# A change to a kernel

A Trainium2 kernel in raw Bass. Each change is traced through the code before it is run; then its result is given, and at the end why.

## The inputs

From the reference program:

~~~python
kernel_name = 'mk_lm_tower_d1_tok_ids512_r4_9d927a'
~~~

The reference program's inputs, by name, type and shape:

~~~text
x: int32 [2, 2048]
L0_tok_weight: float32 [64, 128]
L0_tok_end_ids: int32 [2]
L0_attn_Wq: float32 [8, 16]
L0_attn_Wk: float32 [8, 16]
L0_attn_Wv: float32 [8, 16, 16]
L0_attn_Wm: float32 [128, 128]
L0_ffn_ln_g: float32 [128]
L0_ffn_ln_b: float32 [128]
L0_ffn_w_r: float32 [8, 128]
L0_ffn_b_r: float32 [8]
L0_ffn_W1: float32 [8, 128, 512]
L0_ffn_b1: float32 [8, 512]
L0_ffn_W2: float32 [8, 512, 128]
L0_ffn_b2: float32 [8, 128]
~~~

## The kernel

This version passes the check below. Parts that the changes do not touch are left out, as marked.

~~~python
from contextlib import ExitStack
import numpy as np
import concourse.bass as bass
from concourse import mybir
F32 = mybir.dt.float32
F32R = mybir.dt.float32r
BF16 = mybir.dt.bfloat16
I32 = mybir.dt.int32
ALU = mybir.AluOpType
ACT = mybir.ActivationFunctionType
AX = mybir.AxisListType
P = 128
B, T, D = 2, 2048, 128
SYM = 64
STATES = 3
CLS = STATES * SYM
ROWS = B * CLS
NT = ROWS // P
H, HD = 8, 16
HA = HD + 1
LOW = 32
KR = LOW + B * H
E, DH = 8, 512
FT = DH // P
J = T // P
EPS = 1e-5
HALF = 64
PAIRS = H // 2
ABSENT = 1e18
BANK = 512
UNITS = NT * PAIRS
GR = LOW + E
def build(nc, x, weight, end_ids, columns, wv, wm, b_r, w1, ffn_columns, w2, out):
    ctx = ExitStack()
    with ctx:
        def sb(name, shape, dt=F32):
            return ctx.enter_context(nc.sbuf_tensor(name, shape, dt))
        def sem(name):
            return ctx.enter_context(nc.semaphore(name))
        ps = ctx.enter_context(nc.psum_tensor("ps", [P, 8, BANK], F32))
# ... lines 41 to 46 left out
        wv_diag = sb("wv_diag", [P, D])
# ... lines 48 to 57 left out
        w2_lo = sb("w2_lo", [P, E, FT, D], F32R)
        ident = sb("ident", [P, P])
        ident_b = sb("ident_b", [B * J, B * J], BF16)
        pick = sb("pick", [KR, B * H], F32R)
        mixed_pick = sb("mixed_pick", [KR, H, P], F32R)
        iota_part = sb("iota_part", [P, 1])
        iota_row = sb("iota_row", [P, SYM], BF16)
        iota_code = sb("iota_code", [P, B * STATES])
# ... lines 66 to 69 left out
        before = sb("before", [P, E, E])
# ... lines 71 to 85 left out
        total_none = sb("total_none", [B, P])
        carry_row = sb("carry_row", [B, P + 1])
        carry = sb("carry", [P, B])
        count_row = sb("count_row", [B * STATES, SYM])
        is_absent = sb("is_absent", [B * STATES, SYM])
        penalty = sb("penalty", [B * STATES, STATES, SYM], BF16)
        count = sb("count", [P, B * STATES])
# ... lines 93 to 97 left out
        mv = sb("mv", [P, NT, 2])
        var = sb("var", [P, 2, NT])
        rstd = sb("rstd", [P, 2, NT])
        xn = sb("xn", [P, 2, D])
        xn_t = sb("xn_t", [P, 2 * P])
        h0 = sb("h0", [P, NT, D])
        u_h0 = sb("u_h0", [P, NT, D])
        q_cols = sb("q_cols", [P, H])
        k_cols = sb("k_cols", [P, 3, B, H])
        keys_hl = sb("keys_hl", [KR, CLS], F32R)
        neg_q = sb("neg_q", [P, NT, H])
        v_aug = sb("v_aug", [P, STATES, PAIRS, 2, HA])
        v_cnt = sb("v_cnt", [P, B, STATES, PAIRS, HALF])
        RING = 4
        dist = sb("dist", [P, RING, STATES, 2, SYM])
        iota_sym = (dist[:].rearrange("p r s m c -> p (r s m c)")[:, 0:SYM * B * J // 2].bitcast(BF16)
                    .rearrange("p (c t) -> p c t", c=SYM))
        near = sb("near", [P, UNITS, 2])
        shift = sb("shift", [P, UNITS, 2])
        prob_t = sb("prob_t", [P, RING, STATES, P])
        hot_sym = (prob_t[:].rearrange("p r s q -> p (r s q)")[:, 0:SYM * B * J // 2].bitcast(BF16)
                   .rearrange("p (c t) -> p c t", c=SYM))
        rden = sb("rden", [P, NT, PAIRS, 2])
        o_sb = sb("o_sb", [P, 2, 2 * P])
        heads = sb("heads", [P, NT, PAIRS, 2, HD])
        heads_t = sb("heads_t", [P, NT, P])
        h1 = sb("h1", [P, NT, D])
# ... lines 125 to 148 left out
        base = w1_flat[:, 2 * FT * ROWS:2 * FT * ROWS + ROWS].rearrange("p (t d) -> p t d", t=NT)
# ... lines 150 to 169 left out
        select_ready = sem("select_ready")
        diag_ready = sem("diag_ready")
        aug_zero = sem("aug_zero")
        small_ident = sem("small_ident")
        mixed_ready = sem("mixed_ready")
        gather_ready = sem("gather_ready")
        h0_done = sem("h0_done")
        h0_ready = sem("h0_ready")
        var_ready = sem("var_ready")
        rstd_ready = sem("rstd_ready")
        var3_ready = sem("var3_ready")
        rstd3_ready = sem("rstd3_ready")
        xn_ready = sem("xn_ready")
        xnt_done = sem("xnt_done")
        xnt_ready = sem("xnt_ready")
        qk_cols = sem("qk_cols")
        q_done = sem("q_done")
        v_done = sem("v_done")
        negq_ready = sem("negq_ready")
# ... lines 189 to 194 left out
        countrow_ready = sem("countrow_ready")
        penalty_ready = sem("penalty_ready")
        keyrow_done = sem("keyrow_done")
        key_split = sem("key_split")
        count_done = sem("count_done")
# ... lines 200 to 205 left out
        dist_ready = sem("dist_ready")
        near_ready = sem("near_ready")
        prob_ready = sem("prob_ready")
        pt_done = sem("pt_done")
        pt_act = sem("pt_act")
        pt_dve = sem("pt_dve")
        o_done = sem("o_done")
        o_taken = sem("o_taken")
        oback_done = sem("oback_done")
        headst_done = sem("headst_done")
        headst_ready = sem("headst_ready")
        heads_ready = sem("heads_ready")
        att_done = sem("att_done")
        att_read = sem("att_read")
# ... lines 220 to 226 left out
        logit_done = sem("logit_done")
        logit_read = sem("logit_read")
# ... lines 229 to 255 left out
        BK_H0, BK_XNT, BK_QV, BK_CNT, BK_CHAIN, BK_PT = 4, 5, 6, 7, 3, 4
        O_BANKS = (7, 2)
        ROUTE_BANKS = (3, 4, 5)
        KB = 2
        EARLY_W2 = 5
        QCOL = 2 * P
        TILE_COLS = (slice(0, P), slice(P, 2 * P), slice(HALF, HALF + P))
        PARTS = (((0, 0, P),), ((0, 0, HALF), (1, HALF, P)), ((1, 0, P),))
        HOT_STEPS = NT * J // 4
        Y_GROUPS = B * J // 2
        OUTPUTS = [(0, 1), (1, 1)] + [(g, 2) for g in range(2, Y_GROUPS - 2, 2)] + [(Y_GROUPS - 2, 1), (Y_GROUPS - 1, 1)]
        SMALL = 3
        def by_act(unit):
            return unit in (0, 2, 3, 5, 6, 8, 9, 10)
        def acts_before(unit):
            return len([k for k in range(unit) if by_act(k)])
        def pt_taken(eng, unit):
            if by_act(unit):
                eng.wait_ge(pt_act, acts_before(unit) + 1)
            else:
                eng.wait_ge(pt_dve, unit - acts_before(unit) + 1)
# ... lines 277 to 295 left out
        def _(pool):
            n = 0
            def step(ins):
                nonlocal n
                n += 1
                ins.then_inc(pool_step, 1)
            def settle():
                pool.wait_ge(pool_step, n)
            G = nc.gpsimd
            step(G.memset(ident[:], 0.0))
            step(G.memset(head_mask[:], 1.0))
            settle()
            G.affine_select(out=ident[:], in_=ident[:], compare_op=ALU.not_equal, fill=1.0,
                            base=0, pattern=[[-1, P]], channel_multiplier=1).then_inc(ident_ready, 1)
            G.iota(iota_part[:], pattern=[[0, 1]], base=0, channel_multiplier=1,
                   allow_small_or_imprecise_dtypes=True).then_inc(ident_ready, 1)
            G.iota(iota_row[:], pattern=[[1, SYM]], base=0, channel_multiplier=0,
                   allow_small_or_imprecise_dtypes=True).then_inc(iota_ready, 1)
            step(G.affine_select(out=head_mask[:], in_=head_mask[:], compare_op=ALU.is_ge, fill=0.0,
                                 base=0, pattern=[[-HD, H]], channel_multiplier=1))
# ... lines 316 to 335 left out
                settle()
            G.affine_select(out=before[:], in_=before[:], compare_op=ALU.is_gt, fill=0.0, base=0,
                            pattern=[[1, E], [-1, E]], channel_multiplier=0).then_inc(select_ready, 1)
            G.memset(v_aug[:], 0.0).then_inc(aug_zero, 1)
            G.memset(v_cnt[:], 0.0).then_inc(aug_zero, 1)
            G.memset(gate[:], 0.0).then_inc(gate_zero, 1)
            pool.wait_ge(var_ready, 1)
            G.tensor_tensor(rstd[:, 1, 0:2], var[:, 1, 0:2], neg_half[:, 0:2], ALU.pow).then_inc(rstd_ready, 1)
            def low_w1(e):
                pool.wait_ge(w1_hi_ready, e + 1)
                G.tensor_tensor(w1_lo[:, e], w1_f[:, e], w1_hi[:, e].bitcast(F32), ALU.subtract).then_inc(w1_lo_ready, 1)
            def low_w2(e):
                pool.wait_ge(w2_hi_ready, e + 1)
                G.tensor_tensor(w2_lo[:, e], w2_f[:, e], w2_hi[:, e].bitcast(F32), ALU.subtract).then_inc(w2_lo_ready, 1)
            def roots(i):
                for k in (1, 0):
                    pool.wait_ge(var3_ready, 2 * i + 2 - k)
                    G.tensor_tensor(rstd3[:, i, k:k + 1], var3[:, i, k:k + 1], neg_half[:, 0:1],
                                    ALU.pow).then_inc(rstd3_ready, 1)
# ... lines 355 to 367 left out
            def sum_up(e):
                pool.wait_ge(term_ready, e + 1)
                if e == 0:
                    pool.wait_ge(baset_ready, 1)
                else:
                    pool.wait_ge(acc_ready, e)
                G.tensor_tensor(acc, acc, term[:, e % 2], ALU.add).then_inc(acc_ready, 1)
# ... lines 375 to 387 left out
        def _(act):
# ... lines 389 to 397 left out
            def high_w1(e):
                act.wait_ge(w1_in[e // 2], 16)
                nc.scalar.activation(w1_hi[:, e], w1_f[:, e], ACT.Copy).then_inc(w1_hi_ready, 1)
            def high_w2(e):
                act.wait_ge(w2_in[e // 2], 32)
                nc.scalar.activation(w2_hi[:, e], w2_f[:, e], ACT.Copy).then_inc(w2_hi_ready, 1)
            def squares(unit):
                i, k = unit // PAIRS, unit % PAIRS
                act.wait_ge(kb_done, unit + 1)
                if unit >= RING:
                    act.wait_ge(pt_done, unit - RING + 1)
                for m in range(2):
                    h = 2 * k + m
                    nc.scalar.activation(dist[:, unit % RING, :, m],
                                         ps[:, unit % KB, m * CLS:(m + 1) * CLS].rearrange("p (s c) -> p s c", s=STATES),
                                         ACT.Square, bias=neg_q[:, i, h:h + 1]).then_inc(dist_ready, 1)
            def exps(unit):
                act.wait_ge(near_ready, unit + 1)
                for m in range(2):
                    d = dist[:, unit % RING, :, m]
                    nc.scalar.activation(d, d, ACT.Exp, scale=-1.0 / HD ** 0.5,
                                         bias=shift[:, unit, m:m + 1]).then_inc(prob_ready, 1)
            def take(unit):
                if by_act(unit):
                    act.wait_ge(pt_done, unit + 1)
                    if unit >= RING:
                        act.wait_ge(o_done, unit - RING + 1)
                    nc.scalar.activation(prob_t[:, unit % RING], ps[:, BK_PT + unit % 3, 0:STATES * P]
                                         .rearrange("p (s q) -> p s q", s=STATES), ACT.Copy).then_inc(pt_act, 1)
            for e in range(E):
                high_w1(e)
            act.wait_ge(negq_ready, 1)
            squares(0)
            squares(1)
            for unit in range(UNITS):
                if unit + 2 < UNITS:
                    squares(unit + 2)
                exps(unit)
                if unit >= 1:
                    take(unit - 1)
                if unit >= 4 and unit < 4 + EARLY_W2:
                    high_w2(unit - 4)
            take(UNITS - 1)
            act.wait_ge(shifted_ready, 1)
            nc.scalar.activation(e_exp[:], shifted[:], ACT.Exp).then_inc(gexp_ready, 1)
            nc.scalar.activation(warm2[:], iota_part[:], ACT.Gelu)
            act.wait_ge(small_in, 16 * SMALL)
            def take_gates(e):
                act.wait_ge(gateb_done, e + 1)
                if e >= 2:
                    act.wait_ge(term_ready, e - 1)
                nc.scalar.activation(gate_bc[:, e % 2], ps[:, 6, 0:ROWS], ACT.Copy).then_inc(gateb_ready, 1)
# ... lines 450 to 473 left out
        def _(dve):
            n = 0
            def step(ins):
                nonlocal n
                n += 1
                ins.then_inc(dve_step, 1)
            def settle():
                dve.wait_ge(dve_step, n)
            V = nc.vector
# ... lines 483 to 517 left out
            def moments(src, i, st, m):
                step(V.bn_stats(st[:, i], src))
                settle()
                step(V.bn_aggr(m[:, i], st[:, i]))
                settle()
# ... lines 523 to 547 left out
            def hot_symbols(b):
                half = slice(b * J, (b + 1) * J)
                V.tensor_tensor(hot_sym[:, :, half], x_b[:, half].unsqueeze(1).to_broadcast([P, SYM, J]),
                                iota_sym[:, :, half], ALU.is_equal).then_inc(hot_ready, 1)
# ... lines 552 to 558 left out
            dve.wait_ge(mask_ready, 1)
            V.tensor_scalar(q_cols[:], head_mask[:], wq_col, None, ALU.mult).then_inc(qk_cols, 1)
            V.memset(k_cols[:, 1], 0.0).then_inc(qk_cols, 1)
            for g in (0, 2):
                V.tensor_scalar(k_cols[:, g], head_mask[:].unsqueeze(1).to_broadcast([P, B, H]), wk_col,
                                None, ALU.mult).then_inc(qk_cols, 1)
            dve.wait_ge(wv_in, 16)
            V.tensor_tensor(wv_diag[:].rearrange("p (h e) -> p h e", h=H), wv_rows[:].unsqueeze(1).to_broadcast([P, H, HD]),
                            head_mask[:].unsqueeze(2).to_broadcast([P, H, HD]), ALU.mult).then_inc(diag_ready, 1)
            dve.wait_ge(xnt_done, 1)
            V.tensor_copy(xn_t[:], ps[:, BK_XNT, 0:2 * P]).then_inc(xnt_ready, 1)
            V.tensor_copy(pick[0:LOW], ident[0:LOW, 0:B * H]).then_inc(small_ident, 1)
            V.tensor_copy(pick[LOW:KR], ident[LOW:KR, LOW:KR]).then_inc(small_ident, 1)
            dve.wait_ge(select_ready, 1)
            dve.wait_ge(countrow_done, 1)
            V.tensor_copy(count_row[:], ps[0:B * STATES, BK_CNT, 192:192 + SYM]).then_inc(countrow_ready, 1)
            dve.wait_ge(countrow_ready, 1)
            step(V.tensor_scalar(is_absent[:], count_row[:], 0.0, None, ALU.is_equal))
            settle()
            pens = [B * STATES, STATES, SYM]
            V.tensor_tensor(penalty[:], is_absent[:].unsqueeze(1).to_broadcast(pens),
                            state_absent[:].unsqueeze(2).to_broadcast(pens), ALU.mult).then_inc(penalty_ready, 1)
            dve.wait_ge(keyrow_done, 1)
            V.tensor_copy(keys_hl[:], ps[0:KR, BK_CHAIN, 0:CLS]).then_inc(key_split, 1)
            dve.wait_ge(key_split, 1)
            V.tensor_tensor(keys_hl[LOW:KR], ps[LOW:KR, BK_CHAIN, 0:CLS], keys_hl[LOW:KR].bitcast(F32),
                            ALU.subtract).then_inc(key_split, 1)
            dve.wait_ge(q_done, 1)
            V.tensor_scalar(neg_q[:].rearrange("p t h -> p (t h)"), ps[:, BK_XNT, QCOL:QCOL + NT * H], -1.0, None,
                            ALU.mult).then_inc(negq_ready, 1)
            dve.wait_ge(count_done, 1)
            V.tensor_copy(count[:], ps[:, BK_CNT, 256:256 + B * STATES]).then_inc(count_ready, 1)
            def values_in():
                dve.wait_ge(aug_zero, 2)
                for par in range(2):
                    half = slice(par * HALF, (par + 1) * HALF)
                    dve.wait_ge(v_done, par + 1)
                    step(V.memset(v_aug[half, :, :, par, HD:HA], 1.0))
                    for st in range(STATES):
                        step(V.tensor_copy(v_aug[half, st, :, par, 0:HD],
                                           ps[half, BK_QV, st * D:(st + 1) * D]
                                           .rearrange("p (k m e) -> p k m e", k=PAIRS, m=2)[:, :, par]))
            def pick_by_batch():
                for a, z, c in ((0, LOW, 0), (LOW, KR, LOW)):
                    V.tensor_copy(mixed_pick[a:z].rearrange("k h (b p) -> k b h p", b=B),
                                  ident[a:z, c:c + B * H].rearrange("k (b h) -> k b h", b=B).unsqueeze(3)
                                  .to_broadcast([z - a, B, H, HALF])).then_inc(mixed_ready, 1)
                V.tensor_copy(ident_b[:], ident[0:B * J, 0:B * J]).then_inc(mixed_ready, 1)
            def weigh_values(b):
                if b == 0:
                    dve.wait_ge(count_ready, 1)
                    settle()
                for st in range(STATES):
                    c = b * STATES + st
                    V.tensor_scalar(v_cnt[:, b, st, :, 0:2 * HA], v_aug[:, st].rearrange("p k m e -> p k (m e)"),
                                    count[:, c:c + 1], None, ALU.mult).then_inc(v_ready, 1)
                if b == 0:
                    dve.wait_ge(clsrow_done, 1)
                    V.tensor_copy(cls_row[:], ps[0:B * J, BK_CNT, 384:512]).then_inc(clsrow_ready, 1)
            def rest_of_rows():
                step(V.bn_stats(stats[:, 2], h0[:, 2]))
                settle()
                step(V.bn_aggr(mv[:, 2], stats[:, 2]))
                settle()
                V.tensor_scalar(var[:, 0], mv[:, :, 1], EPS, None, ALU.add).then_inc(var_ready, 1)
                for t, a, z, first in ((0, 0, P, 0), (1, 0, HALF, P), (1, HALF, P, -HALF), (2, 0, P, HALF)):
                    step(V.tensor_scalar(hot_id[a:z, t:t + 1], iota_part[a:z], float(first), None, ALU.add))
            def residual_base(i):
                if i == 0:
                    dve.wait_ge(rstd_ready, 2)
                step(V.tensor_scalar(u_h0[:, i], h0[:, i], mv[:, i, 0:1], rstd[:, 0, i:i + 1], ALU.subtract, ALU.mult))
                settle()
                step(V.tensor_tensor(u_h0[:, i], u_h0[:, i], h0[:, i], ALU.add))
            def nearest(unit):
                dve.wait_ge(dist_ready, 2 * (unit + 1))
                step(V.tensor_reduce(near[:, unit], dist[:, unit % RING].rearrange("p s m c -> p m s c"), AX.XY, ALU.min))
                settle()
                V.tensor_scalar(shift[:, unit], near[:, unit], 1.0 / HD ** 0.5, None, ALU.mult).then_inc(near_ready, 1)
            def take(unit):
                if not by_act(unit):
                    dve.wait_ge(pt_done, unit + 1)
                    if unit >= RING:
                        dve.wait_ge(o_done, unit - RING + 1)
                    V.tensor_copy(prob_t[:, unit % RING], ps[:, BK_PT + unit % 3, 0:STATES * P]
                                  .rearrange("p (s q) -> p s q", s=STATES)).then_inc(pt_dve, 1)
            def take_values(i):
                dve.wait_ge(o_done, PAIRS * (i + 1))
                V.tensor_copy(o_sb[:, i % 2], ps[:, O_BANKS[i % 2], 0:2 * P]).then_inc(o_taken, 1)
            def normalise_heads(i):
                dve.wait_ge(oback_done, i + 1)
                o = (ps[:, BK_CHAIN, 0:2 * P].rearrange("p (k c) -> p k c", k=PAIRS)[:, :, 0:2 * HA]
                     .rearrange("p k (m e) -> p k m e", m=2))
                step(V.reciprocal(rden[:, i], o[:, :, :, HD]))
                settle()
                V.tensor_tensor(heads[:, i], o[:, :, :, 0:HD], rden[:, i].unsqueeze(3).to_broadcast([P, PAIRS, 2, HD]),
                                ALU.mult).then_inc(heads_ready, 1)
            def turn_heads(i):
                dve.wait_ge(headst_done, i + 1)
                V.tensor_copy(heads_t[:, i], ps[:, BK_CHAIN, 2 * P:3 * P]).then_inc(headst_ready, 1)
            def residual(i):
                dve.wait_ge(att_done, i + 1)
                V.tensor_tensor(h1[:, i], ps[:, BK_CHAIN, 3 * P:4 * P], u_h0[:, i], ALU.add).then_inc(att_read, 1)
                dve.wait_ge(att_read, i + 1)
                moments(h1[:, i], i, stats3, mv3)
                V.tensor_scalar(var3[:, i, 1:2], mv3[:, i, 1:2], 1.0 + EPS, EPS * EPS, ALU.mult, ALU.add).then_inc(var3_ready, 1)
                V.tensor_scalar(var3[:, i, 0:1], mv3[:, i, 1:2], EPS, None, ALU.add).then_inc(var3_ready, 1)
            def double_norm(i):
                dve.wait_ge(rstd3_ready, 2 * i + 1)
                V.tensor_scalar(hn[:, i], h1[:, i], mv3[:, i, 0:1], rstd3[:, i, 1:2], ALU.subtract, ALU.mult).then_inc(hn_ready, 1)
            def take_rows(i):
                c = slice(i * P, (i + 1) * P)
                dve.wait_ge(hnt_done, i + 1)
                V.tensor_scalar(hn_t[:, c], ps[:, ROUTE_BANKS[i], 0:P], g_col, b_col, ALU.mult,
                                ALU.add).then_inc(hnt_ready, 1)
            def split_rows(i):
                c = slice(i * P, (i + 1) * P)
                dve.wait_ge(hnt_ready, i + 1)
                V.tensor_copy(hn_hi[:, c], hn_t[:, c]).then_inc(hn_split, 1)
                dve.wait_ge(hn_split, 2 * i + 1)
                V.tensor_tensor(hn_lo[:, c], hn_t[:, c], hn_hi[:, c].bitcast(F32), ALU.subtract).then_inc(hn_split, 1)
            def read_logits(i):
                dve.wait_ge(logit_done, i + 1)
                V.tensor_tensor(logit[:, i], ps[:, ROUTE_BANKS[i], P:P + E], br_row[:], ALU.add).then_inc(logit_read, 1)
            def base_rows(i):
                dve.wait_ge(rstd3_ready, 2 * i + 2)
                step(V.tensor_scalar(w_ln[:, i], h1[:, i], mv3[:, i, 0:1], rstd3[:, i, 0:1], ALU.subtract, ALU.mult))
                settle()
                V.tensor_tensor(base[:, i], h1[:, i], w_ln[:, i], ALU.add).then_inc(base_ready, 1)
            pick_by_batch()
            dve.wait_ge(small_in, 16 * SMALL)
            for unit in range(UNITS):
                i, k = unit // PAIRS - 1, unit % PAIRS
                if unit != 1:
                    nearest(unit)
                if i >= 0 and k == 2:
                    normalise_heads(i)
                if i >= 0 and k == 3:
                    residual(i)
                if unit == 9:
# ... lines 698 to 705 left out
                if unit == 2:
                    weigh_values(1)
                    rest_of_rows()
                if 3 <= unit < 3 + NT:
                    residual_base(unit - 3)
                if i >= 0 and k == 1:
                    take_values(i)
                if i >= 0 and k == 2:
                    turn_heads(i)
                if i >= 0 and k == 3:
# ... lines 716 to 718 left out
                if unit == 9:
                    read_logits(0)
            take(UNITS - 1)
            take_values(2)
            normalise_heads(2)
            take_rows(1)
            turn_heads(2)
# ... lines 726 to 761 left out
            def low_half(e, f):
                k = e * FT + f
                dve.wait_ge(hi_ready, k + 1)
                if e >= 2:
                    dve.wait_ge(down_done, k - 2 * FT + 1)
                V.tensor_tensor(hid_lo[:, e % 2, f], hid[:, e % 2, f], hid_hi[:, e % 2, f].bitcast(F32),
                                ALU.subtract).then_inc(lo_ready, 1)
            def weigh(e, rows=slice(0, ROWS)):
                dve.wait_ge(down_done, FT * (e + 1))
                dve.wait_ge(gateb_ready, e + 1)
                if e >= 2:
                    dve.wait_ge(acc_ready, e - 1)
                V.scalar_tensor_tensor(out=term[:, e % 2, rows], in0=ps[:, 4 + e % 2, rows],
                                       scalar=b2_col[:, e:e + 1], in1=gate_bc[:, e % 2, rows],
                                       op0=ALU.add, op1=ALU.mult).then_inc(term_ready, 1)
            def one_hot(g):
                t, j = g // (J // 4), g % (J // 4) * 4
                dve.wait_ge(bc_done, g + 1)
                V.tensor_scalar(hot[:, t, j:j + 4], ps[:, 7, :].rearrange("p (j t) -> p j t", j=4),
                                hot_id[:, t:t + 1], None, ALU.is_equal).then_inc(hot_out, 1)
# ... lines 782 to 816 left out
        def _(pe):
            M = nc.tensor.matmul
# ... lines 819 to 846 left out
            M(ps[0:KR, BK_CHAIN, 0:CLS], batch_sel[:].rearrange("k g b h -> k (g b h)"),
              penalty[:].rearrange("k s c -> k (s c)"), start=False, stop=True).then_inc(keyrow_done, 1)
            for i in range(NT):
                mm = M(ps[:, BK_XNT, QCOL + i * H:QCOL + (i + 1) * H], xn_t[:, TILE_COLS[i]], q_cols[:], start=True, stop=True)
            mm.then_inc(q_done, 1)
            pe.wait_ge(countrow_ready, 1)
            for k in range(2):
                mm = M(ps[k * HALF:(k + 1) * HALF, BK_CNT, 256:256 + B * STATES], count_row[:],
                       ident[0:B * STATES, 0:B * STATES], start=True, stop=True)
            mm.then_inc(count_done, 1)
            def values(par):
                pe.wait_ge(diag_ready, 1)
                for st in range(STATES):
                    mm = M(ps[par * HALF:(par + 1) * HALF, BK_QV, st * D:(st + 1) * D],
                           xn_t[:, st * SYM:(st + 1) * SYM], wv_diag[:], start=True, stop=True)
                mm.then_inc(v_done, 1)
            def keys(unit):
                i, k = unit // PAIRS, unit % PAIRS
                if unit >= KB:
                    pe.wait_ge(dist_ready, 2 * (unit - KB + 1))
                if unit == PAIRS:
                    pe.wait_ge(mixed_ready, 3)
                for m in range(2):
                    h = 2 * k + m
                    row = i // 2 * H + h
                    sel = mixed_pick[:, h] if i == 1 else pick[:, row:row + 1].to_broadcast([KR, P])
                    mm = M(ps[:, unit % KB, m * CLS:(m + 1) * CLS], sel, keys_hl[:], start=True, stop=True)
                mm.then_inc(kb_done, 1)
            def turn_probs(unit):
                pe.wait_ge(prob_ready, 2 * (unit + 1))
                if unit == 2:
                    pe.wait_ge(v_ready, 1)
                if unit >= 3:
                    pt_taken(pe, unit - 3)
                for st in range(STATES):
                    mm = nc.tensor.transpose(ps[:, BK_PT + unit % 3, st * P:(st + 1) * P],
                                             dist[:, unit % RING, st].rearrange("p m c -> p (m c)"), ident[:])
                mm.then_inc(pt_done, 1)
            def weighted(unit):
                i, k = unit // PAIRS, unit % PAIRS
                pt_taken(pe, unit)
                if unit == 0:
                    pe.wait_ge(clsrow_ready, 1)
                pe.wait_ge(v_ready, STATES if i == 0 else B * STATES)
                if k == 0 and i >= 2:
                    pe.wait_ge(o_taken, i - 1)
                base, col = k % 2 * HALF, k // 2 * P
                for b, a, z in PARTS[i]:
                    for st in range(STATES):
                        mm = M(ps[base:base + HALF, O_BANKS[i % 2], col + a:col + z], v_cnt[:, b, st, k],
                               prob_t[:, unit % RING, st, a:z], start=(st == 0), stop=(st == STATES - 1))
                mm.then_inc(o_done, 1)
            def turn_values(i):
                pe.wait_ge(o_taken, i + 1)
                if i == 0:
                    pe.wait_ge(key_split, 2)
                elif i == 1:
                    pe.wait_ge(logit_read, 1)
                else:
                    pe.wait_ge(att_read, i)
                for c in range(2):
                    mm = nc.tensor.transpose(ps[:, BK_CHAIN, c * P:(c + 1) * P], o_sb[:, i % 2, c * P:(c + 1) * P], ident[:])
                mm.then_inc(oback_done, 1)
            def turn_back(i):
                pe.wait_ge(heads_ready, i + 1)
                nc.tensor.transpose(ps[:, BK_CHAIN, 2 * P:3 * P], heads[:, i].rearrange("p k m d -> p (k m d)"),
                                    ident[:]).then_inc(headst_done, 1)
            def output(i):
                pe.wait_ge(headst_ready, i + 1)
                if i == 0:
                    pe.wait_ge(small_in, 16 * SMALL)
                M(ps[:, BK_CHAIN, 3 * P:4 * P], heads_t[:, i], wm_sb[:], start=True, stop=True).then_inc(att_done, 1)
            def turn_rows(i):
                pe.wait_ge(hn_ready, i + 1)
                if i == 0:
                    pe.wait_ge(att_read, 1)
                nc.tensor.transpose(ps[:, ROUTE_BANKS[i], 0:P], hn[:, i], ident[:]).then_inc(hnt_done, 1)
            def route(i):
                pe.wait_ge(hnt_ready, i + 1)
                M(ps[:, ROUTE_BANKS[i], P:P + E], hn_t[:, i * P:(i + 1) * P], wr_t, start=True, stop=True).then_inc(logit_done, 1)
            pe.wait_ge(small_ident, 2)
            pe.wait_ge(key_split, 2)
            keys(0)
            keys(1)
            values(0)
            values(1)
            pe.wait_ge(count_ready, 1)
            nc.tensor.transpose(ps[0:B * J, BK_CNT, 384:512], cls[:].rearrange("p b j -> p (b j)"),
                                ident[:]).then_inc(clsrow_done, 1)
            keys(2)
            for unit in range(UNITS):
                i, k = unit // PAIRS - 1, unit % PAIRS
                if i >= 0 and k == 2:
                    turn_values(i)
                if i >= 0 and k == 3:
                    output(i)
                if unit >= 2:
# ... lines 944 to 953 left out
            weighted(UNITS - 2)
            weighted(UNITS - 1)
            turn_rows(1)
            turn_values(2)
            turn_back(2)
            route(1)
            output(2)
            def up(e, f, rows=slice(0, ROWS)):
                k = e * FT + f
                pe.wait_ge(w1_lo_ready, e + 1)
                if k >= 4:
                    pe.wait_ge(gelu_ready, k - 3)
                dst = ps[:, k % 4, rows]
                c = slice(f * P, (f + 1) * P)
                M(dst, w1_hi[:, e, c], hn_hi[:, rows], start=True, stop=False)
                M(dst, w1_hi[:, e, c], hn_lo[:, rows], start=False, stop=False)
                return M(dst, w1_lo[:, e, c], hn_hi[:, rows], start=False, stop=True)
# ... lines 971 to 980 left out
            def gates(e):
                if e >= 1:
                    pe.wait_ge(gateb_ready, e)
                else:
                    pe.wait_ge(baset_ready, 1)
                M(ps[:, 6, 0:ROWS], pick[0:GR, e:e + 1].to_broadcast([GR, P]), gates_hl[:], start=True,
                  stop=True).then_inc(gateb_done, 1)
# ... lines 988 to 1013 left out
            def turn_base():
                pe.wait_ge(gate_split, 2)
                pe.wait_ge(base_ready, NT)
                for i in range(NT):
                    mm = nc.tensor.transpose(ps[:, 6, i * P:(i + 1) * P], base[:, i], ident[:])
                mm.then_inc(baset_done, 1)
            def turn_gates():
                pe.wait_ge(gate_ready, 1)
                for i in range(NT):
                    nc.tensor.transpose(ps[0:GR, 6, i * P:(i + 1) * P], gate[:, i].rearrange("p g e -> p (g e)"),
                                        ident[:]).then_inc(gatet_done, 1)
# ... lines 1025 to 1068 left out
def kernel(**inputs):
# ... lines 1070 to 1087 left out
    for name, a in laid.items():
        a = np.ascontiguousarray(a)
        arrays[f"in_{name}"] = a
        args.append(nc.dram_tensor(f"in_{name}", a.shape, mybir.dt.from_np(a.dtype), kind="ExternalInput").ap())
    args.append(nc.dram_tensor("out_y", (B, T, D), F32, kind="ExternalOutput").ap())
# ... lines 1093 to 1096 left out
~~~

## The check

Each version is built for the chip and then run in the instruction-level simulator with its race detector on. The run must end, and the outputs must be finite and agree with the reference within bounds. A version can fail by a data race, a semaphore race, a deadlock, NaN or inf, wrong values, a read of memory that it has not written, or a refusal by the build. The simulator fills memory that was never written with NaN and refuses most reads of bytes that still belong to an earlier tile.

## Change 1, to the kernel above

~~~diff
--- before.py
+++ after.py
@@ -58,8 +58,8 @@
         w2_lo = sb("w2_lo", [P, E, FT, D], F32R)
         ident = sb("ident", [P, P])
         ident_b = sb("ident_b", [B * J, B * J], BF16)
-        pick = sb("pick", [KR, B * H], F32R)
-        mixed_pick = sb("mixed_pick", [KR, H, P], F32R)
+        pick = sb("pick", [P, B * H], F32R)
+        mixed_pick = sb("mixed_pick", [P, H, P], F32R)
         iota_part = sb("iota_part", [P, 1])
         iota_row = sb("iota_row", [P, SYM], BF16)
         iota_code = sb("iota_code", [P, B * STATES])
@@ -86,7 +86,7 @@
         total_none = sb("total_none", [B, P])
         carry_row = sb("carry_row", [B, P + 1])
         carry = sb("carry", [P, B])
-        count_row = sb("count_row", [B * STATES, SYM])
+        count_row = sb("count_row", [B * STATES, 2, SYM])
         is_absent = sb("is_absent", [B * STATES, SYM])
         penalty = sb("penalty", [B * STATES, STATES, SYM], BF16)
         count = sb("count", [P, B * STATES])
@@ -100,25 +100,26 @@
         rstd = sb("rstd", [P, 2, NT])
         xn = sb("xn", [P, 2, D])
         xn_t = sb("xn_t", [P, 2 * P])
+        xn_twice = sb("xn_twice", [P, STATES, 2, SYM])
         h0 = sb("h0", [P, NT, D])
         u_h0 = sb("u_h0", [P, NT, D])
         q_cols = sb("q_cols", [P, H])
         k_cols = sb("k_cols", [P, 3, B, H])
-        keys_hl = sb("keys_hl", [KR, CLS], F32R)
+        keys_hl = sb("keys_hl", [P, CLS], F32R)
         neg_q = sb("neg_q", [P, NT, H])
         v_aug = sb("v_aug", [P, STATES, PAIRS, 2, HA])
-        v_cnt = sb("v_cnt", [P, B, STATES, PAIRS, HALF])
+        v_cnt = sb("v_cnt", [P, B, STATES, PAIRS, 2 * HA])
+        base_scale = sb("base_scale", [P, NT])
+        base_shift = sb("base_shift", [P, NT])
         RING = 4
         dist = sb("dist", [P, RING, STATES, 2, SYM])
         iota_sym = (dist[:].rearrange("p r s m c -> p (r s m c)")[:, 0:SYM * B * J // 2].bitcast(BF16)
                     .rearrange("p (c t) -> p c t", c=SYM))
         near = sb("near", [P, UNITS, 2])
-        shift = sb("shift", [P, UNITS, 2])
         prob_t = sb("prob_t", [P, RING, STATES, P])
         hot_sym = (prob_t[:].rearrange("p r s q -> p (r s q)")[:, 0:SYM * B * J // 2].bitcast(BF16)
                    .rearrange("p (c t) -> p c t", c=SYM))
         rden = sb("rden", [P, NT, PAIRS, 2])
-        o_sb = sb("o_sb", [P, 2, 2 * P])
         heads = sb("heads", [P, NT, PAIRS, 2, HD])
         heads_t = sb("heads_t", [P, NT, P])
         h1 = sb("h1", [P, NT, D])
@@ -170,6 +171,8 @@
         select_ready = sem("select_ready")
         diag_ready = sem("diag_ready")
         aug_zero = sem("aug_zero")
+        pick_zero = sem("pick_zero")
+        key_zero = sem("key_zero")
         small_ident = sem("small_ident")
         mixed_ready = sem("mixed_ready")
         gather_ready = sem("gather_ready")
@@ -182,6 +185,7 @@
         xn_ready = sem("xn_ready")
         xnt_done = sem("xnt_done")
         xnt_ready = sem("xnt_ready")
+        twice_ready = sem("twice_ready")
         qk_cols = sem("qk_cols")
         q_done = sem("q_done")
         v_done = sem("v_done")
@@ -210,8 +214,8 @@
         pt_act = sem("pt_act")
         pt_dve = sem("pt_dve")
         o_done = sem("o_done")
-        o_taken = sem("o_taken")
-        oback_done = sem("oback_done")
+        base_coef = sem("base_coef")
+        u_ready = sem("u_ready")
         headst_done = sem("headst_done")
         headst_ready = sem("headst_ready")
         heads_ready = sem("heads_ready")
@@ -260,11 +264,12 @@
         EARLY_W2 = 5
         QCOL = 2 * P
         TILE_COLS = (slice(0, P), slice(P, 2 * P), slice(HALF, HALF + P))
-        PARTS = (((0, 0, P),), ((0, 0, HALF), (1, HALF, P)), ((1, 0, P),))
         HOT_STEPS = NT * J // 4
         Y_GROUPS = B * J // 2
         OUTPUTS = [(0, 1), (1, 1)] + [(g, 2) for g in range(2, Y_GROUPS - 2, 2)] + [(Y_GROUPS - 2, 1), (Y_GROUPS - 1, 1)]
         SMALL = 3
+        def heads_parts(i):
+            return (1, 3, 4)[i]
         def by_act(unit):
             return unit in (0, 2, 3, 5, 6, 8, 9, 10)
         def acts_before(unit):
@@ -303,6 +308,7 @@
                 pool.wait_ge(pool_step, n)
             G = nc.gpsimd
             step(G.memset(ident[:], 0.0))
+            G.memset(pick[:].bitcast(F32), 0.0).then_inc(pick_zero, 1)
             step(G.memset(head_mask[:], 1.0))
             settle()
             G.affine_select(out=ident[:], in_=ident[:], compare_op=ALU.not_equal, fill=1.0,
@@ -336,8 +342,9 @@
                 settle()
             G.affine_select(out=before[:], in_=before[:], compare_op=ALU.is_gt, fill=0.0, base=0,
                             pattern=[[1, E], [-1, E]], channel_multiplier=0).then_inc(select_ready, 1)
+            G.memset(keys_hl[:].bitcast(F32), 0.0).then_inc(key_zero, 1)
             G.memset(v_aug[:], 0.0).then_inc(aug_zero, 1)
-            G.memset(v_cnt[:], 0.0).then_inc(aug_zero, 1)
+            G.memset(mixed_pick[:].bitcast(F32), 0.0).then_inc(key_zero, 1)
             G.memset(gate[:], 0.0).then_inc(gate_zero, 1)
             pool.wait_ge(var_ready, 1)
             G.tensor_tensor(rstd[:, 1, 0:2], var[:, 1, 0:2], neg_half[:, 0:2], ALU.pow).then_inc(rstd_ready, 1)
@@ -410,13 +417,12 @@
                     h = 2 * k + m
                     nc.scalar.activation(dist[:, unit % RING, :, m],
                                          ps[:, unit % KB, m * CLS:(m + 1) * CLS].rearrange("p (s c) -> p s c", s=STATES),
-                                         ACT.Square, bias=neg_q[:, i, h:h + 1]).then_inc(dist_ready, 1)
+                                         ACT.Square, scale=1.0 / HD ** 0.25, bias=neg_q[:, i, h:h + 1]).then_inc(dist_ready, 1)
             def exps(unit):
                 act.wait_ge(near_ready, unit + 1)
                 for m in range(2):
                     d = dist[:, unit % RING, :, m]
-                    nc.scalar.activation(d, d, ACT.Exp, scale=-1.0 / HD ** 0.5,
-                                         bias=shift[:, unit, m:m + 1]).then_inc(prob_ready, 1)
+                    nc.scalar.activation(d, d, ACT.Exp, scale=-1.0, bias=near[:, unit, m:m + 1]).then_inc(prob_ready, 1)
             def take(unit):
                 if by_act(unit):
                     act.wait_ge(pt_done, unit + 1)
@@ -429,9 +435,16 @@
             act.wait_ge(negq_ready, 1)
             squares(0)
             squares(1)
+            def residual_base(i):
+                if i == 0:
+                    act.wait_ge(base_coef, 1)
+                nc.scalar.activation(u_h0[:, i], h0[:, i], ACT.Identity, scale=base_scale[:, i:i + 1],
+                                     bias=base_shift[:, i:i + 1]).then_inc(u_ready, 1)
             for unit in range(UNITS):
                 if unit + 2 < UNITS:
                     squares(unit + 2)
+                if 3 <= unit < 3 + NT:
+                    residual_base(unit - 3)
                 exps(unit)
                 if unit >= 1:
                     take(unit - 1)
@@ -567,38 +580,44 @@
                             head_mask[:].unsqueeze(2).to_broadcast([P, H, HD]), ALU.mult).then_inc(diag_ready, 1)
             dve.wait_ge(xnt_done, 1)
             V.tensor_copy(xn_t[:], ps[:, BK_XNT, 0:2 * P]).then_inc(xnt_ready, 1)
+            dve.wait_ge(pick_zero, 1)
+            V.tensor_copy(xn_twice[:], ps[:, BK_XNT, 0:CLS].rearrange("p (s c) -> p s c", s=STATES).unsqueeze(2)
+                          .to_broadcast([P, STATES, 2, SYM])).then_inc(twice_ready, 1)
             V.tensor_copy(pick[0:LOW], ident[0:LOW, 0:B * H]).then_inc(small_ident, 1)
             V.tensor_copy(pick[LOW:KR], ident[LOW:KR, LOW:KR]).then_inc(small_ident, 1)
             dve.wait_ge(select_ready, 1)
             dve.wait_ge(countrow_done, 1)
-            V.tensor_copy(count_row[:], ps[0:B * STATES, BK_CNT, 192:192 + SYM]).then_inc(countrow_ready, 1)
+            V.tensor_copy(count_row[:], ps[0:B * STATES, BK_CNT, 192:192 + SYM].unsqueeze(1)
+                          .to_broadcast([B * STATES, 2, SYM])).then_inc(countrow_ready, 1)
             dve.wait_ge(countrow_ready, 1)
-            step(V.tensor_scalar(is_absent[:], count_row[:], 0.0, None, ALU.is_equal))
+            step(V.tensor_scalar(is_absent[:], count_row[:, 0], 0.0, None, ALU.is_equal))
             settle()
             pens = [B * STATES, STATES, SYM]
             V.tensor_tensor(penalty[:], is_absent[:].unsqueeze(1).to_broadcast(pens),
                             state_absent[:].unsqueeze(2).to_broadcast(pens), ALU.mult).then_inc(penalty_ready, 1)
             dve.wait_ge(keyrow_done, 1)
-            V.tensor_copy(keys_hl[:], ps[0:KR, BK_CHAIN, 0:CLS]).then_inc(key_split, 1)
+            dve.wait_ge(key_zero, 1)
+            V.tensor_copy(keys_hl[0:KR], ps[0:KR, BK_CHAIN, 0:CLS]).then_inc(key_split, 1)
             dve.wait_ge(key_split, 1)
             V.tensor_tensor(keys_hl[LOW:KR], ps[LOW:KR, BK_CHAIN, 0:CLS], keys_hl[LOW:KR].bitcast(F32),
                             ALU.subtract).then_inc(key_split, 1)
             dve.wait_ge(q_done, 1)
-            V.tensor_scalar(neg_q[:].rearrange("p t h -> p (t h)"), ps[:, BK_XNT, QCOL:QCOL + NT * H], -1.0, None,
-                            ALU.mult).then_inc(negq_ready, 1)
+            V.tensor_scalar(neg_q[:].rearrange("p t h -> p (t h)"), ps[:, BK_XNT, QCOL:QCOL + NT * H],
+                            -1.0 / HD ** 0.25, None, ALU.mult).then_inc(negq_ready, 1)
             dve.wait_ge(count_done, 1)
             V.tensor_copy(count[:], ps[:, BK_CNT, 256:256 + B * STATES]).then_inc(count_ready, 1)
             def values_in():
-                dve.wait_ge(aug_zero, 2)
+                dve.wait_ge(aug_zero, 1)
+                dve.wait_ge(v_done, 1)
                 for par in range(2):
                     half = slice(par * HALF, (par + 1) * HALF)
-                    dve.wait_ge(v_done, par + 1)
                     step(V.memset(v_aug[half, :, :, par, HD:HA], 1.0))
                     for st in range(STATES):
                         step(V.tensor_copy(v_aug[half, st, :, par, 0:HD],
                                            ps[half, BK_QV, st * D:(st + 1) * D]
                                            .rearrange("p (k m e) -> p k m e", k=PAIRS, m=2)[:, :, par]))
             def pick_by_batch():
+                dve.wait_ge(key_zero, 2)
                 for a, z, c in ((0, LOW, 0), (LOW, KR, LOW)):
                     V.tensor_copy(mixed_pick[a:z].rearrange("k h (b p) -> k b h p", b=B),
                                   ident[a:z, c:c + B * H].rearrange("k (b h) -> k b h", b=B).unsqueeze(3)
@@ -610,7 +629,7 @@
                     settle()
                 for st in range(STATES):
                     c = b * STATES + st
-                    V.tensor_scalar(v_cnt[:, b, st, :, 0:2 * HA], v_aug[:, st].rearrange("p k m e -> p k (m e)"),
+                    V.tensor_scalar(v_cnt[:, b, st], v_aug[:, st].rearrange("p k m e -> p k (m e)"),
                                     count[:, c:c + 1], None, ALU.mult).then_inc(v_ready, 1)
                 if b == 0:
                     dve.wait_ge(clsrow_done, 1)
@@ -623,17 +642,15 @@
                 V.tensor_scalar(var[:, 0], mv[:, :, 1], EPS, None, ALU.add).then_inc(var_ready, 1)
                 for t, a, z, first in ((0, 0, P, 0), (1, 0, HALF, P), (1, HALF, P, -HALF), (2, 0, P, HALF)):
                     step(V.tensor_scalar(hot_id[a:z, t:t + 1], iota_part[a:z], float(first), None, ALU.add))
-            def residual_base(i):
-                if i == 0:
-                    dve.wait_ge(rstd_ready, 2)
-                step(V.tensor_scalar(u_h0[:, i], h0[:, i], mv[:, i, 0:1], rstd[:, 0, i:i + 1], ALU.subtract, ALU.mult))
-                settle()
-                step(V.tensor_tensor(u_h0[:, i], u_h0[:, i], h0[:, i], ALU.add))
+            def residual_coefficients():
+                dve.wait_ge(rstd_ready, 2)
+                step(V.tensor_scalar(base_scale[:], rstd[:, 0], 1.0, None, ALU.add))
+                V.scalar_tensor_tensor(out=base_shift[:], in0=mv[:, :, 0], scalar=-1.0, in1=rstd[:, 0], op0=ALU.mult,
+                                       op1=ALU.mult).then_inc(base_coef, 1)
             def nearest(unit):
                 dve.wait_ge(dist_ready, 2 * (unit + 1))
-                step(V.tensor_reduce(near[:, unit], dist[:, unit % RING].rearrange("p s m c -> p m s c"), AX.XY, ALU.min))
-                settle()
-                V.tensor_scalar(shift[:, unit], near[:, unit], 1.0 / HD ** 0.5, None, ALU.mult).then_inc(near_ready, 1)
+                V.tensor_reduce(near[:, unit], dist[:, unit % RING].rearrange("p s m c -> p m s c"), AX.XY,
+                                ALU.min).then_inc(near_ready, 1)
             def take(unit):
                 if not by_act(unit):
                     dve.wait_ge(pt_done, unit + 1)
@@ -641,22 +658,22 @@
                         dve.wait_ge(o_done, unit - RING + 1)
                     V.tensor_copy(prob_t[:, unit % RING], ps[:, BK_PT + unit % 3, 0:STATES * P]
                                   .rearrange("p (s q) -> p s q", s=STATES)).then_inc(pt_dve, 1)
-            def take_values(i):
+            def normalise_heads(i):
                 dve.wait_ge(o_done, PAIRS * (i + 1))
-                V.tensor_copy(o_sb[:, i % 2], ps[:, O_BANKS[i % 2], 0:2 * P]).then_inc(o_taken, 1)
-            def normalise_heads(i):
-                dve.wait_ge(oback_done, i + 1)
-                o = (ps[:, BK_CHAIN, 0:2 * P].rearrange("p (k c) -> p k c", k=PAIRS)[:, :, 0:2 * HA]
-                     .rearrange("p k (m e) -> p k m e", m=2))
-                step(V.reciprocal(rden[:, i], o[:, :, :, HD]))
+                o = ps[:, O_BANKS[i % 2], 0:B * PAIRS * 2 * HA].rearrange("p (b k m e) -> p b k m e", b=B, k=PAIRS, m=2)
+                rows = ((0, P, 0),) if i != 1 else ((0, HALF, 0), (HALF, P, 1))
+                for a, z, b in rows:
+                    step(V.reciprocal(rden[a:z, i], o[a:z, b, :, :, HD]))
                 settle()
-                V.tensor_tensor(heads[:, i], o[:, :, :, 0:HD], rden[:, i].unsqueeze(3).to_broadcast([P, PAIRS, 2, HD]),
-                                ALU.mult).then_inc(heads_ready, 1)
+                for a, z, b in rows:
+                    V.tensor_tensor(heads[a:z, i], o[a:z, b, :, :, 0:HD], rden[a:z, i].unsqueeze(3)
+                                    .to_broadcast([z - a, PAIRS, 2, HD]), ALU.mult).then_inc(heads_ready, 1)
             def turn_heads(i):
                 dve.wait_ge(headst_done, i + 1)
                 V.tensor_copy(heads_t[:, i], ps[:, BK_CHAIN, 2 * P:3 * P]).then_inc(headst_ready, 1)
             def residual(i):
                 dve.wait_ge(att_done, i + 1)
+                dve.wait_ge(u_ready, i + 1)
                 V.tensor_tensor(h1[:, i], ps[:, BK_CHAIN, 3 * P:4 * P], u_h0[:, i], ALU.add).then_inc(att_read, 1)
                 dve.wait_ge(att_read, i + 1)
                 moments(h1[:, i], i, stats3, mv3)
@@ -690,8 +707,6 @@
                 i, k = unit // PAIRS - 1, unit % PAIRS
                 if unit != 1:
                     nearest(unit)
-                if i >= 0 and k == 2:
-                    normalise_heads(i)
                 if i >= 0 and k == 3:
                     residual(i)
                 if unit == 9:
@@ -706,10 +721,10 @@
                 if unit == 2:
                     weigh_values(1)
                     rest_of_rows()
-                if 3 <= unit < 3 + NT:
-                    residual_base(unit - 3)
+                if unit == 3:
+                    residual_coefficients()
                 if i >= 0 and k == 1:
-                    take_values(i)
+                    normalise_heads(i)
                 if i >= 0 and k == 2:
                     turn_heads(i)
                 if i >= 0 and k == 3:
@@ -719,7 +734,6 @@
                 if unit == 9:
                     read_logits(0)
             take(UNITS - 1)
-            take_values(2)
             normalise_heads(2)
             take_rows(1)
             turn_heads(2)
@@ -850,15 +864,14 @@
                 mm = M(ps[:, BK_XNT, QCOL + i * H:QCOL + (i + 1) * H], xn_t[:, TILE_COLS[i]], q_cols[:], start=True, stop=True)
             mm.then_inc(q_done, 1)
             pe.wait_ge(countrow_ready, 1)
-            for k in range(2):
-                mm = M(ps[k * HALF:(k + 1) * HALF, BK_CNT, 256:256 + B * STATES], count_row[:],
-                       ident[0:B * STATES, 0:B * STATES], start=True, stop=True)
-            mm.then_inc(count_done, 1)
-            def values(par):
+            M(ps[:, BK_CNT, 256:256 + B * STATES], count_row[:].rearrange("k m c -> k (m c)"),
+              ident[0:B * STATES, 0:B * STATES], start=True, stop=True).then_inc(count_done, 1)
+            def values():
                 pe.wait_ge(diag_ready, 1)
+                pe.wait_ge(twice_ready, 1)
                 for st in range(STATES):
-                    mm = M(ps[par * HALF:(par + 1) * HALF, BK_QV, st * D:(st + 1) * D],
-                           xn_t[:, st * SYM:(st + 1) * SYM], wv_diag[:], start=True, stop=True)
+                    mm = M(ps[:, BK_QV, st * D:(st + 1) * D], xn_twice[:, st].rearrange("p m c -> p (m c)"), wv_diag[:],
+                           start=True, stop=True)
                 mm.then_inc(v_done, 1)
             def keys(unit):
                 i, k = unit // PAIRS, unit % PAIRS
@@ -869,7 +882,7 @@
                 for m in range(2):
                     h = 2 * k + m
                     row = i // 2 * H + h
-                    sel = mixed_pick[:, h] if i == 1 else pick[:, row:row + 1].to_broadcast([KR, P])
+                    sel = mixed_pick[:, h] if i == 1 else pick[:, row:row + 1].to_broadcast([P, P])
                     mm = M(ps[:, unit % KB, m * CLS:(m + 1) * CLS], sel, keys_hl[:], start=True, stop=True)
                 mm.then_inc(kb_done, 1)
             def turn_probs(unit):
@@ -889,26 +902,21 @@
                     pe.wait_ge(clsrow_ready, 1)
                 pe.wait_ge(v_ready, STATES if i == 0 else B * STATES)
                 if k == 0 and i >= 2:
-                    pe.wait_ge(o_taken, i - 1)
-                base, col = k % 2 * HALF, k // 2 * P
-                for b, a, z in PARTS[i]:
-                    for st in range(STATES):
-                        mm = M(ps[base:base + HALF, O_BANKS[i % 2], col + a:col + z], v_cnt[:, b, st, k],
-                               prob_t[:, unit % RING, st, a:z], start=(st == 0), stop=(st == STATES - 1))
+                    pe.wait_ge(heads_ready, heads_parts(i - 2))
+                o = ps[:, O_BANKS[i % 2], 0:B * PAIRS * 2 * HA].rearrange("p (b n) -> p b n", b=B)
+                for st in range(STATES):
+                    n = slice(k * 2 * HA, (k + 1) * 2 * HA)
+                    if i == 1:
+                        mm = M(o[:, :, n], prob_t[:, unit % RING, st], v_cnt[:, :, st, k], start=(st == 0),
+                               stop=(st == STATES - 1))
+                    else:
+                        mm = M(o[:, 0, n], prob_t[:, unit % RING, st], v_cnt[:, i // 2, st, k], start=(st == 0),
+                               stop=(st == STATES - 1))
                 mm.then_inc(o_done, 1)
-            def turn_values(i):
-                pe.wait_ge(o_taken, i + 1)
-                if i == 0:
-                    pe.wait_ge(key_split, 2)
-                elif i == 1:
-                    pe.wait_ge(logit_read, 1)
-                else:
+            def turn_back(i):
+                pe.wait_ge(heads_ready, heads_parts(i))
+                if i >= 1:
                     pe.wait_ge(att_read, i)
-                for c in range(2):
-                    mm = nc.tensor.transpose(ps[:, BK_CHAIN, c * P:(c + 1) * P], o_sb[:, i % 2, c * P:(c + 1) * P], ident[:])
-                mm.then_inc(oback_done, 1)
-            def turn_back(i):
-                pe.wait_ge(heads_ready, i + 1)
                 nc.tensor.transpose(ps[:, BK_CHAIN, 2 * P:3 * P], heads[:, i].rearrange("p k m d -> p (k m d)"),
                                     ident[:]).then_inc(headst_done, 1)
             def output(i):
@@ -928,16 +936,13 @@
             pe.wait_ge(key_split, 2)
             keys(0)
             keys(1)
-            values(0)
-            values(1)
+            values()
             pe.wait_ge(count_ready, 1)
             nc.tensor.transpose(ps[0:B * J, BK_CNT, 384:512], cls[:].rearrange("p b j -> p (b j)"),
                                 ident[:]).then_inc(clsrow_done, 1)
             keys(2)
             for unit in range(UNITS):
                 i, k = unit // PAIRS - 1, unit % PAIRS
-                if i >= 0 and k == 2:
-                    turn_values(i)
                 if i >= 0 and k == 3:
                     output(i)
                 if unit >= 2:
@@ -954,7 +959,6 @@
             weighted(UNITS - 2)
             weighted(UNITS - 1)
             turn_rows(1)
-            turn_values(2)
             turn_back(2)
             route(1)
             output(2)
~~~

### Trace

1. Hunks in diff order.
 - `pick`, `mixed_pick`, `keys_hl` grow from KR=48 to 128 partitions. `count_row` gains a doubled axis.
 - `xn_twice`, `base_scale` and `base_shift` are new. `v_cnt` loses its padding to 64 columns. `shift` and `o_sb` go.
 - Semaphores `pick_zero`, `key_zero`, `twice_ready`, `base_coef`, `u_ready` come; `o_taken`, `oback_done` go.
 - `PARTS` goes; `heads_parts` = 1, 3, 4.
 - Pool: memsets of `pick`, `keys_hl`, `mixed_pick`; the `v_cnt` memset goes.
 - ACT: Square and Exp scaling changes; `residual_base` moves here.
 - DVE: `xn_twice` copy, doubled `count_row`, `neg_q` factor, one-step `nearest`, coefficients, `normalise_heads` straight from banks 7/2.
 - PE: one count matmul, joined `values`, `weighted` with operands swapped, `turn_values` removed, `turn_back` waits changed.

2. Padded rows. `keys` now contracts 128 rows. Who writes rows 48..127? `G.memset(pick[:].bitcast(F32), 0.0)` precedes `dve.wait_ge(pick_zero, 1)` and the two pick copies; PE waits `small_ident` 2. `keys_hl` is zeroed first of two `key_zero` increments. DVE waits 1 before its copy and 2 before `pick_by_batch`; both come from Pool's queue in that order. PE waits `key_split` 2 and, at unit 4, `mixed_ready` 3. Rows 0..47 are overwritten by 0:32 and 32:48. The extra products are 0·0. The zeros are written through an F32 view of an F32R tensor; zero is exact in either form, and the Trainium skill states no rule about that writer.

3. `xn_twice`. Its DVE copy reads bank 5, columns 0:192, after `xnt_ready` is already raised. Can the q matmuls, writing bank 5 columns 256:280, collide with it? They follow on PE the matmul that consumes `penalty`, which DVE writes after the copy; the wait on it lies in left-out lines, but printed `pe.wait_ge(countrow_ready, 1)` comes after q. The `penalty` operand cannot be read correctly without such a wait, and DVE is strict FIFO. The copy is then over. `values()` additionally waits `twice_ready`.

4. Values and counts. `xn_twice[:, st]` is [128, 2·64], so output partition m·64+c holds symbol c; bank 6 columns st·128 as before. One `v_done` increment matches `dve.wait_ge(v_done, 1)`. `count_row` as [6,128] against ident [6,6] gives [128,6]: the same counts on both halves. `is_absent` reads `count_row[:, 0]`, shape [6,64]. `v_aug` is zeroed under `aug_zero` 1, and `v_cnt[:, b, st]`, [128,4,34], is now fully written, so dropping its memset leaves no unwritten byte.

5. Distances. HD=16, so the scale is 0.5 and `neg_q` is -0.5q. Square gives (k-q)²/4, which equals the old distance times 1/4. Exp(-d+near) equals the old result, with `near` already scaled. The huge absent term, about 1e18, squares to 2.5e35, finite in fp32. `nearest` increments `near_ready` on the reduction itself, after its read of `dist` and write of `near`; ACT then overwrites `dist`. Ordered.

6. Residual base. h0 + (h0-mean)·rstd equals h0·(1+rstd) - mean·rstd. `base_scale` and `base_shift` hold these. `base_coef` rises only on the second DVE op. Is `base_scale` complete? The Trainium skill calls the VectorE queue strict FIFO, and its hazard is for an immediately following op; the later op's completion therefore covers the earlier one. Deadlock test at unit 3: ACT has issued squares through 5, then waits for DVE's unit 3. DVE's `nearest(3)` needs only squares(3), and `rstd_ready` 2 was awaited at the same unit before. DVE's `residual(0)` at unit 7 waits `u_ready` 1, raised at ACT unit 3. No cycle in the printed lines.

7. `weighted`. `prob_t[:, slot, st]` is stationary [class, query]; `v_cnt[:, b, st, k]` is moving, 34 columns. Output is [query, 34] at b·136+k·34. For i=1 both output and moving operand are [128,2,34]. Total columns are 272, within one 512 bank. Does `start=True` for k=1 spoil k=0? It clears bits over the bank, not data, and k=0's three matmuls have finished their accumulation by then. Groups are sequential, so no partial sum is cut.
 Tile 2 uses o[:,0] with batch 1's values, and `normalise_heads(2)` reads b=0. Tile 1 reads b=0 on rows 0:64 and b=1 on 64:128. The slices match.

8. Bank reuse. `normalise_heads(0)` at unit 5 waits `o_done` 4 and reads bank 7 while PE is in bank 2. `weighted(8)` waits `heads_ready` 1. Tile 1 raises it twice, to 3; tile 2 to 4. `turn_back` waits 1, 3, 4: equal. Both reciprocals are settled before the multiplies, and each multiply takes one PSUM input plus `rden` in SBUF. Later users of banks 2 and 7 come behind `turn_back(1)` and `turn_back(2)` on PE, which have waited for these reads. At the start, `weighted(0)` waits `clsrow_ready`, so bank 7's `count` and `cls` reads are over.

9. `turn_back(1)`. The removed `turn_values(1)` carried `pe.wait_ge(logit_read, 1)`. Bank 3 is also `ROUTE_BANKS[0]`, and `read_logits(0)` reads its columns 128:136 at the end of DVE's unit 9. `normalise_heads(1)` comes earlier in unit 9, so `heads_ready` 3 does not cover that read. Columns 256:384 do not overlap it, but the bank does, and a PE write against a VectorE read in one bank collides.
 Is there another order? `turn_probs(10)` waits `prob_ready` 22, hence `near_ready` 11, hence `nearest(10)`, which is behind `read_logits(0)` in DVE's FIFO. If `turn_back(1)` stands after `turn_probs(10)` on PE, the read is over. The calls of both are left out. `turn_heads(1)` and the old `normalise_heads(1)` were in DVE unit 10, the latter waiting `oback_done` 2 from `turn_values(1)` in PE's unit 10, so `turn_back` is in unit 10 or later. The order inside that unit is not printed. This stays open, with no printed line showing the bad order.

10. `turn_back(0)` lost `key_split` 2, but PE waits it before `keys(0)`. `turn_back(2)` keeps `att_read` 2. At the tail PE runs `weighted(11)`, `turn_rows(1)`, `turn_back(2)`, `route(1)`, and DVE runs `normalise_heads(2)`, `take_rows(1)`, `turn_heads(2)`: each wait is fed by an earlier entry, so no cycle. SBUF shrinks on balance (`o_sb` 2048 bytes and `v_cnt` 2880 bytes gone, against 1536 plus 256 added and small columns).

11. Weighing. Arithmetic, shapes, counts and first writers agree. The riskiest new access is `turn_back(1)` writing bank 3 beside `read_logits(0)`; it is ordered through `prob_ready` if it follows `turn_probs(10)`, which is likely but unprinted. The second is the F32 view for F32R zeros. The forecast is a pass, with a bank conflict as the main alternative.

Verdict before the run: it passes the check (chance of passing: 70 in 100).

### Result

The version failed with a data race.

~~~text
PsumBankConflict: PSUM bank conflict (core 0): PE WRITE(ps) and the earlier DVE READ(ps) both use PSUM bank 3, partitions 0-31, and nothing orders them: the earlier instruction is DVE instruction #108 and engine PE is only synchronized with DVE instructions through #107.
Prior Instruction I-787 : DVE TensorTensor wait:S[logit_done]>=1 out=[dt.float32@logit_set:[[24, 128], [1, 8]]] in=[dt.float32@ps_set+1664:[[4096, 128], [1, 8]], dt.float32@br_row_set:[[8, 128], [1, 8]]] op=AluOpType.add  update:S[logit_read]++1
Current Instruction I-1274 :  PE Matmult wait:S[att_read]>=1 out=[dt.float32@ps_set+1792:[[4096, 128], [1, 128]]] in=[dt.float32@ident_set:[[128, 128], [1, 128]], dt.float32@heads_set+128:[[384, 128], [1, 128]]] start_tensor_calc=True stop_tensor_calc=True is_transpose=True tile_size=(128, 128) tile_position=(0, 0)  update:S[headst_done]++1
~~~

## Trying a fix

Step 9 found it. PE's transpose is `turn_back(1)`, whose `att_read` 1 covers DVE only through #107; `read_logits(0)`, the bank 3 read, is #108. The removed `turn_values(1)` held `pe.wait_ge(logit_read, 1)`. That wait must return in `turn_back(1)`, the first later chain write.

~~~diff
--- before.py
+++ after.py
@@ -916,4 +916,6 @@
             def turn_back(i):
                 pe.wait_ge(heads_ready, heads_parts(i))
+                if i == 1:
+                    pe.wait_ge(logit_read, 1)
                 if i >= 1:
                     pe.wait_ge(att_read, i)
~~~

The wait puts the transpose after DVE #108. It should not deadlock: the passing kernel made the same wait at the start of PE unit 10, so `route(0)` already stood before it, and `turn_back(1)` comes no earlier. `logit_read` rises only in DVE order. `turn_back(0)` is covered by `key_split`, and `turn_back(2)` keeps `att_read` 2. The remaining risk is a later fault, in the tail or left-out lines, that this stop hid. Chance of passing: 87 in 100.

The patched version passed the check.

The run confirms that with the `logit_read` wait back in `turn_back(1)` the kernel passes; it was not run on a chip. The patch cures the fault: the transpose now waits for the completion of `read_logits(0)` itself. The try named the wrong wait for #107: `att_read` 1 is raised by `residual(0)` in DVE's unit 7, while `heads_ready` 3, raised by `normalise_heads(1)` in unit 9, reaches further and still stops before #108. It keeps the whole change and gives up only a possible overlap of the two. That `route(0)` stands before the wait was inferred from the passing kernel, since its call is left out.

## Why change 1 failed

The deciding rule comes from the Trainium skill's PSUM page: two engines on one bank and quadrant need ordering even where their columns are disjoint. Before the change, `turn_values(1)` waited on PE for the logit read, which covered `turn_back(1)` behind it in PE's queue.

A run on a chip can go wrong too: the skill says an overlap raises `PSUM_COLLISION`, mostly gives colliding readers wrong data, and is not arbitrated. Whether the two would overlap in time is not known.

The trace in hindsight. Step 9 found the removed wait, the shared bank and the fact that `heads_ready` 3 does not cover the read, then left open whether `turn_probs(10)` shelters the write. Step 11 went wrong: it called the sheltering order "likely but unprinted" and forecast a pass on it. The place of the `turn_back(1)` call among PE's left-out lines is indeed not printed, but what is printed was enough to withhold a pass: neither remaining wait in `turn_back(1)` covers `read_logits(0)`, and the wait that did had been deleted. The message also settles the order: had `turn_probs(10)` stood before the transpose on PE, its wait would have covered `nearest(10)`, which is behind #108. Step 9's bound, `turn_back(1)` in unit 10 or later, holds, since the old `turn_back(1)` had to follow `turn_values(1)` in PE's unit 10; it does not settle the order inside that unit.

Step 8's claim that later users of the banks wait for these reads concerns only banks 2 and 7 and says nothing of bank 3. Step 10 counts the 2048 bytes of `o_sb` and the 2880 of `v_cnt` correctly. Step 6 rests `base_scale` on DVE queue order and itself names the skill's hazard for an immediately following op; the patched version passes with those lines unchanged.

To carry over. When a removed block carried a semaphore wait, check each PSUM bank and quadrant that the surviving instructions touch against every other engine's access there, at any columns. For each earlier access, require a remaining order, by a wait directly or through other engines, that reaches at least as far as that access.
